# A change to a kernel

A Trainium2 kernel in raw Bass. Each change is traced through the code before it is run; then its result is given, and at the end why.

## The inputs

From the reference program:

~~~python
kernel_name = 'mk_decoder_postln_d1_seqx_r4_4f60dd'
~~~

The reference program's inputs, by name, type and shape:

~~~text
x: float32 [4, 512, 256]
ctx_1024: float32 [4, 512, 256]
L0_attn_q_w: float32 [256, 256]
L0_attn_k_w: float32 [256, 256]
L0_attn_v_w: float32 [256, 256]
L0_attn_b_w: float32 [4, 256]
L0_attn_convq_w: float32 [256, 4]
L0_attn_convk_w: float32 [256, 4]
L0_attn_convv_w: float32 [256, 4]
L0_attn_fir_s: float32 [4, 64, 3]
L0_attn_fir_l: float32 [4, 64, 31]
L0_attn_fir_wd: float32 [4, 64, 64]
L0_attn_g1_w: float32 [512, 316]
L0_attn_g1_b: float32 [512]
L0_attn_g2_w: float32 [20, 512]
L0_attn_g2_b: float32 [20]
L0_attn_value_bias: float32 [4]
L0_attn_log_temp: float32 [4]
L0_attn_floor_logit: float32 [4]
L0_attn_onorm_w: float32 [64]
L0_attn_o_w: float32 [256, 256]
L0_xattn_Wq: float32 [256, 256]
L0_xattn_bq: float32 [256]
L0_xattn_Wk: float32 [256, 256]
L0_xattn_bk: float32 [256]
L0_xattn_Wv: float32 [256, 256]
L0_xattn_bv: float32 [256]
L0_xattn_Wo: float32 [256, 256]
L0_xattn_bo: float32 [256]
L0_ffn_w_gate: int32 [768, 256]
L0_ffn_w_up: int32 [768, 256]
L0_ffn_w_down: int32 [256, 768]
~~~

## The kernel

This version passes the check below. Parts that the changes do not touch are left out, as marked.

~~~python
from contextlib import ExitStack
import numpy as np
import concourse.bass as bass
from concourse import mybir
F32 = mybir.dt.float32
I32 = mybir.dt.int32
BF16 = mybir.dt.bfloat16
ALU = mybir.AluOpType
ACT = mybir.ActivationFunctionType
AX = mybir.AxisListType
P = 128
B, L, D = 4, 512, 256
H, DK = 4, 64
KT = D // P
TT = L // P
BT = B * TT
NJ = L // DK
CONV_K, FIR_S, FIR_L, FIR_W = 4, 3, 31, 64
LEVELS = 6
GH = 2 * D
NG = 5
HID = 768
MF = HID // P
XH, XD = 16, 16
TOPK = 6
PIECE = 8
NPIECE = D // PIECE
TOEP_BUFS = 4
# ... lines 29 to 35 stand in the diff
    c["ident"] = np.eye(P)
    row, col = i[:, None] % DK, i[None, :] % DK
    c["above"] = (row < col)
    c["mask_upper"] = (i[None, :] >= i[:, None])
    c["level0"] = -((row % 2 == 1) & (col == row - 1)).astype(float)
    c["ident2"] = (row == col)
# ... lines 42 to 47 left out
    heads = np.zeros((P, KT, COLS + 12))
    for m in range(KT):
        heads[i, m, 12 + 2 * m + i // DK] = 1.0
    c["heads"] = heads
# ... lines 52 to 74 left out
    def __init__(self, sem, per_round, base=0):
        self.sem, self.n, self.base = sem, per_round, base
    def at(self, rnd, k):
        return rnd * self.n + (self.base + k)
    def two_before(self, rnd):
        return rnd * self.n + (self.base - self.n)
def carve(arena, sizes, at=0):
    out = {}
    for name, shape in sizes.items():
        n = int(np.prod(shape))
        v = arena[:, at:at + n]
        if len(shape) == 2:
            v = v.rearrange("p (a b) -> p a b", a=shape[0])
        elif len(shape) == 3:
            v = v.rearrange("p (a b c) -> p a b c", a=shape[0], b=shape[1])
        elif len(shape) == 4:
            v = v.rearrange("p (a b c d) -> p a b c d", a=shape[0], b=shape[1], c=shape[2])
        out[name] = v
        at += n
    assert at <= arena.shape[1], (at, arena.shape)
    return out
def over_last(ap, n):
    return ap.unsqueeze(len(ap.shape)).broadcast_to(list(ap.shape) + [n])
def over_tiles(ap, n):
    return ap.unsqueeze(1).broadcast_to([ap.shape[0], n] + list(ap.shape[1:]))
def norm_statistics(dve, scratch, b, x, buf, sig, summed):
# ... lines 101 to 109 left out
    v.tensor_scalar(buf["ve"], buf["mv"][:, :, 1], 1e-5, None, ALU.add).then_inc(sig["ln_st"].sem, 1)
# ... lines 111 to 115 left out
def layer(nc, dr, out):
    ctx = ExitStack()
    with ctx:
        def sb(name, shape, dt=F32):
            return ctx.enter_context(nc.sbuf_tensor(name, shape, dt))
        def signals(stage, names, free, pair=False):
            return {n: Signal(nc.alloc_semaphore(name=f"{n}_{stage}"), k, (k * pair + 1) if n in free else 0)
# ... lines 123 to 125 left out
        banks = ctx.enter_context(nc.psum_tensor("bank", [P, 8, 512], F32))
        bank = [banks[:, i, :] for i in range(8)]
# ... lines 128 to 130 left out
        arena = sb("arena", [P, 30624])
# ... lines 132 to 134 left out
        ident = const["ident"]
# ... lines 136 to 141 left out
        qkv_w = sb("qkv_w", [P, KT, 3 * D])
# ... lines 143 to 153 left out
        conv_w = sb("conv_w", [P, 6, CONV_K])
# ... lines 155 to 165 left out
        g2_bias = sb("g2_bias", [P, NG * H])
        gate_par = sb("gate_par", [P, 3, H])
        inv_temp = sb("inv_temp", [P, H])
        inv_temp5 = sb("inv_temp5", [P, H, NG])
        floor = sb("floor", [P, H])
        keep = sb("keep", [P, H])
# ... lines 172 to 175 left out
        loaded = Signal(ctx.enter_context(nc.semaphore("loaded")), 0)
        ready = Signal(ctx.enter_context(nc.semaphore("ready")), 0)
        scratch = sb("scratch", [P, 1])[:]
        n_loads = [0]
        WL = B * NJ * D
        filtered = arena[:, 0:WL].rearrange("p (f t c) -> p f t c", f=2, c=D)
        SHORT, DELTA, PLAIN, WIDE, LONG = range(NG)
        TOEP = 2 * DK * PIECE
        toep = [arena[:, WL + i * TOEP:WL + (i + 1) * TOEP].rearrange("p (f c) -> p f c", c=PIECE) for i in range(TOEP_BUFS)]
        A2 = carve(arena, {
            "xT": (KT, L), "kq": (2, 4, L), "k_tok": (2, TT, D), "v_sc": (TT, D),
# ... lines 187 to 190 left out
            at=WL + TOEP_BUFS * TOEP)
        s2 = signals(2, {
            "xT_in": 16, "proj": 4, "tap_last": 4, "conv": 12, "silu": 4, "squares": 2, "beta_mm": 1, "beta_rows": 1, "beta_rows_out": 1, "ssq_mm": 1, "q_rows": 1, "q_rows_out": 1,
# ... lines 194 to 199 left out
        toep_in = [ctx.enter_context(nc.semaphore(f"toep_in{i}")) for i in range(TOEP_BUFS)]
        heads = const["heads"][:, :].rearrange("p (m c) -> p m c", m=KT)
        by_token = lambda x: x.rearrange("p (t c) -> p t c", t=TT)
        def load_keys_xT(sp, b):
            sp.dma_start(A2["xT"], dr["xT"][b].rearrange("(k p) t -> p k t", p=P)).then_inc(s2["xT_in"].sem, 16)
        def load_toep(sp, piece):
            i = piece % TOEP_BUFS
            for f in range(2):
# ... lines 208 to 215 stand in the diff
            "sums_out": 1, "pads": 0}, ())
        def tap_one(nc, acc, src, m, j):
# ... lines 218 to 224 stand in the diff
                def load_xT(b):
                    sp.dma_start(A1[b % 2]["xT"], dr["xT"][b].rearrange("(k p) t -> p k t", p=P))\
                        .then_inc(s1[f"xT_in{b % 2}"].sem, 16)
                def load(dst, src):
                    sp.dma_start(dst, src).then_inc(loaded.sem, 16)
                    n_loads[0] += 1
                load_xT(0)
                sp.dma_start(qkv_w[:], dr["qkv_wT"].rearrange("(k p) n -> p k n", p=P)).then_inc(first_loaded.sem, 16)
                sp.dma_start(conv_w[:], dr["conv_w"].rearrange("(m p) j -> p m j", p=P)).then_inc(first_loaded.sem, 16)
                sp.dma_start(short_w[:], dr["fir_s"].rearrange("(k p) j -> p k j", p=P)).then_inc(first_loaded.sem, 16)
                sp.dma_start(ident[:], dr["c_ident"]).then_inc(first_loaded.sem, 16)
                load_xT(1)
                for n in const:
                    if n != "ident":
                        load(const[n][:], dr["c_" + n])
                sp.wait_ge(s1["pads"].sem, PADS)
# ... lines 241 to 243 left out
                load(g2_w[:, :, 0:NG * H], dr["g2_wT"].rearrange("(k p) n -> p k n", p=P))
# ... lines 245 to 250 left out
                load(g2_bias[:], dr["g2_b"].partition_broadcast(P))
                load(gate_par[:, :, :].rearrange("p a h -> p (a h)"), dr["gate_par"].partition_broadcast(P))
                for b in range(2, B):
                    sp.wait_ge(s1["proj"].sem, s1["proj"].at(b - 2, 2))
                    load_xT(b)
                load_keys_xT(sp, 0)
                for n in range(TOEP_BUFS):
# ... lines 258 to 330 stand in the diff
                act.wait_ge(first_loaded.sem, 16 * 4)
                def taps_last(b):
                    for m in range(KT):
# ... lines 334 to 352 stand in the diff
                def v_out(b):
# ... lines 354 to 398 stand in the diff
                dve.wait_ge(first_loaded.sem, 16 * 4)
                dve.wait_ge(s1["pads"].sem, PADS)
                def conv(b):
                    for m in range(KT):
                        for j in range(1, CONV_K):
                            if j == 1:
# ... lines 405 to 418 stand in the diff
                                continue
# ... lines 420 to 444 stand in the diff
                g.memset(half_exp[:, 1, :], 0.5).then_inc(s1["pads"].sem, 1)
        A3 = []
        for u in range(2):
            a3 = carve(arena, {
                "xT": (KT, L), "statT": (L,),
                "hdnT": (GH // P, L), "lgr": (P,), "lg": (TT, H, NG), "mx": (TT, H), "w": (TT, H, NG),
                "sq_b": (1024,), "x": (TT, D), "pv": (TT, D), "ps": (TT, D), "pd": (TT, D), "onT": (KT, L), "ssh": (TT * H,),
# ... lines 452 to 461 left out
        def load_turned_rows(sp, b):
            sp.dma_start(A3[b % 2]["xT"], dr["xT"][b].rearrange("(k p) t -> p k t", p=P)).then_inc(s3[f"xT3_in{b % 2}"].sem, 16)
# ... lines 464 to 489 left out
        def branch(n, b):
            t = bass.ds(b * TT, TT)
            src = {SHORT: short[:, t, :], DELTA: delta[:, t, :], PLAIN: v_tiles[:, t, 1, :],
# ... lines 493 to 510 left out
        with nc.Block() as block:
# ... lines 512 to 533 left out
            def _(pe):
# ... lines 535 to 539 left out
                def project(b, m):
                    if m == 0:
                        pe.wait_ge(s2["xT_in"].sem, s2["xT_in"].at(b, 16))
                    if m >= 2:
                        pe.wait_ge(s2["conv"].sem, s2["conv"].at(b, 3 * (m - 1)))
                    elif b:
                        pe.wait_ge(s2["attn_out"].sem, s2["attn_out"].at(b - 1, 4))
                    for k in range(KT):
                        i = mm(proj_bank(m)[:], qkv_w[:, k, m * P:(m + 1) * P], A2["xT"][:, k, :],
                               start=(k == 0), stop=(k == KT - 1))
                    i.then_inc(s2["proj"].sem, 1)
                def beta(b):
                    pe.wait_ge(s2["conv"].sem, s2["conv"].at(b, 9))
# ... lines 553 to 584 left out
                    pe.wait_ge(s2["silu"].sem, s2["silu"].at(b, 2))
# ... lines 586 to 636 left out
                        pe.wait_ge(s2["silu"].sem, s2["silu"].at(b, 4))
# ... lines 638 to 765 left out
                def outputs(b, t):
# ... lines 767 to 777 left out
                    for h in range(H):
                        i = mm(bank[O_BANK][:, col + h * DK:col + (h + 1) * DK], A2["atT"][:, t, h % 2, h // 2, :],
                               A2["U"][:, h * DK:(h + 1) * DK], start=(t == 0 and h == 0), stop=(h == H - 1),
                               skip_group_check=True)
# ... lines 782 to 790 left out
                        pe.wait_ge(s2["conv"].sem, s2["conv"].at(b + 1, 12))
# ... lines 792 to 853 left out
            def _(act):
                a = nc.scalar.activation
                def square(j):
# ... lines 857 to 867 left out
                    a(squares_of(j), rows_of_job(j), ACT.Square).then_inc(s2["squared"].sem, 1)
                def tap_last(b, m):
                    act.wait_ge(s2["proj"].sem, s2["proj"].at(b, m + 1))
                    a(kq_of(b)[:, m, :], proj_bank(m)[:], ACT.Copy, scale=conv_w[:, m, CONV_K - 1:CONV_K])\
                        .then_inc(s2["tap_last"].sem, 1)
                def silu(b, m):
                    act.wait_ge(s2["conv"].sem, s2["conv"].at(b, 3 * m + 3))
                    a(kq_of(b)[:, m, :], kq_of(b)[:, m, :], ACT.Silu).then_inc(s2["silu"].sem, 1)
                def filter_out(n, first=False):
# ... lines 877 to 879 left out
                    nc.scalar.copy(A2["fir_s"], fir_bank(n)[:, 0:D].rearrange("p (g t) -> p g t", g=4)[:, :, ::-1])\
                        .then_inc(s2["windows_out"].sem, 1)
                def tokens_out(n):
                    act.wait_ge(s2["turn_mm"].sem, n + 1)
                    nc.scalar.copy(filtered[:, :, :, n * PIECE:(n + 1) * PIECE].rearrange("p f t c -> p f c t"),
                                   fir_bank(n)[:, D:2 * D].rearrange("p (f c t) -> p f c t", f=2, c=PIECE))\
                        .then_inc(s2["fir_out"].sem, 1)
                def beta_rows_out(b):
                    act.wait_ge(s2["beta_rows"].sem, s2["beta_rows"].at(b, 1))
                    nc.scalar.copy(A2["R"][:, 0:P], bank[KS_BANK][:, 0:P]).then_inc(s2["beta_rows_out"].sem, 1)
# ... lines 890 to 895 stand in the diff
                        nc.scalar.copy(tok_of(b)[:, 2 * i2:2 * i2 + 2, :],
                                       turn_bank(i2)[:].rearrange("p (t c) -> p t c", t=2)).then_inc(s2["k_out"].sem, 1)
                def q_squares(b):
                    for m in range(KT):
                        act.wait_ge(s2["silu"].sem, s2["silu"].at(b, m + 3))
                        a(A2["sq"][:, m, :], qT_of(b)[:, m, :], ACT.Square).then_inc(s2["squares"].sem, 1)
                def k_back_out(b, *parts):
                    for i2 in parts:
                        act.wait_ge(s2["k_back"].sem, s2["k_back"].at(b, i2 + 1))
                        nc.scalar.copy(kT_of(b)[:, :, i2 * D:(i2 + 1) * D], bank[i2][:].rearrange("p (k c) -> p k c", k=KT))\
                            .then_inc(s2["kT_out"].sem, 1)
                def cross_out(b, th):
# ... lines 908 to 910 left out
                    nc.scalar.copy(A2["cross"][0:DK, 2 * th:2 * th + 2, :, :, :].rearrange("p t e k c -> p t e (k c)"),
# ... lines 912 to 935 left out
                def u_out(b, t):
                    act.wait_ge(s2["u_mm"].sem, s2["u_mm"].at(b, t + 1))
                    nc.scalar.copy(A2["U"], bank[KS_BANK][:, D:2 * D]).then_inc(s2["u_out"].sem, 1)
# ... lines 939 to 973 left out
                silu(0, 0)
                tap_last(0, 2)
                filter_out(1)
                silu(0, 1)
                tap_last(0, 3)
                filter_out(2)
# ... lines 980 to 985 stand in the diff
                q_squares(0)
                filter_out(4)
                filter_out(5)
                k_back_out(0, 0, 1)
                filter_out(6)
# ... lines 991 to 998 left out
            def _(dve):
                v = nc.vector
                def conv(b, m):
                    for j in range(1, CONV_K):
                        if j == 1:
                            dve.wait_ge(s2["tap_last"].sem, s2["tap_last"].at(b, m + 1))
                        else:
                            dve.wait_ge(s2["conv"].sem, s2["conv"].at(b, 3 * m + j - 1))
                        tap_one(nc, kq_of(b)[:, m, :], proj_bank(m), m, j).then_inc(s2["conv"].sem, 1)
# ... lines 1008 to 1015 left out
                def k_factors(b):
# ... lines 1017 to 1019 left out
                    v.tensor_scalar(A2["ss"][:, 16:32], A2["th"], 0.5, 0.5, ALU.mult, ALU.add).then_inc(s2["beta_out"].sem, 1)
                    dve.wait_ge(s2["c_steps"].sem, s2["c_steps"].at(b, 2))
                    v.tensor_scalar(A2["ks"], A2["ks"], 1e-6, None, ALU.add).then_inc(s2["c_steps"].sem, 1)
# ... lines 1023 to 1030 left out
                def q_sums(b):
                    dve.wait_ge(s2["ssq_mm"].sem, s2["ssq_mm"].at(b, 1))
                    v.tensor_scalar(A2["ss"][:, 0:16].rearrange("p (t h) -> p t h", t=TT), by_token(turn_bank(0)[:, P:2 * P])[:, :, 0:H], 1e-6, None,
                                    ALU.add).then_inc(s2["ss_eps"].sem, 1)
# ... lines 1035 to 1039 left out
                def gram_masks(b, th):
# ... lines 1041 to 1052 left out
                    v.tensor_tensor(x, x, over_tiles(const["ident2"][:], 4), ALU.add).then_inc(s2["x_out"].sem, 1)
# ... lines 1054 to 1122 left out
                    v.tensor_tensor(A2["S"][:, (t + 1) % 2, :, :], bank[S_BANK][:, 0:D].rearrange("p (k c) -> p k c", k=KT),
                                    over_tiles(const["blocks"][:], KT), ALU.mult).then_inc(s2["s_out"].sem, 1)
# ... lines 1125 to 1300 left out
        with nc.Block() as block:
# ... lines 1302 to 1330 left out
            def _(pe):
# ... lines 1332 to 1391 left out
                def project(b):
                    pe.wait_ge(s3["oT_out"].sem, s3["oT_out"].at(b, 2))
                    pe.wait_ge(s3["st_out"].sem, s3["st_out"].at(min(b + 2, B - 1), 1))
                    for t in range(TT):
                        for k in range(KT):
                            i = mm(y_bank(t // 2)[:, (t % 2) * D:(t % 2 + 1) * D], A3[b % 2]["onT"][:, k, t * P:(t + 1) * P],
                                   ow_w[:, k, :], start=(k == 0), stop=(k == KT - 1))
                        if t % 2:
                            i.then_inc(s3["y_mm"].sem, 1)
# ... lines 1401 to 1560 left out
            def _(act):
# ... lines 1562 to 1590 left out
                def norm_out(b):
                    act.wait_ge(s3["nm_out"].sem, s3["nm_out"].at(b, 1))
                    for t in range(TT):
                        a(delta[:, b * TT + t, :], A3[b % 2]["xr"][:, t, :], ACT.Identity, bias=A3[b % 2]["nm"][:, t:t + 1],
                          scale=A3[b % 2]["rs"][:, t:t + 1]).then_inc(s3["x1_out"].sem, 1)
# ... lines 1596 to 1615 left out
                def v_out(b):
                    spectrum_out(b, "v", lambda i: KVF[b][:, 2 * i:2 * i + 2, D:2 * D])
                def evens_out(p):
                    act.wait_ge(s4["corr_mm"].sem, s4["corr_mm"].at(p, 1))
                    nc.scalar.copy(A4["Es"][rows_of(p), :], bank[CORR_BANK][rows_of(p), 0:HALF]).then_inc(s4["es_out"].sem, 1)
                def exps(p):
                    act.wait_ge(s4["top"].sem, s4["top"].at(p, 3))
                    r = rows_of(p)
                    a(A4["ex"][r, :], A4["co"][r, 0:L], ACT.Exp, bias=A4["nb"][r, :], scale=1.0 / XD).then_inc(s4["exps"].sem, 1)
                    a(A4["e6"][r, :], A4["m8"][r, 0:TOPK], ACT.Exp, bias=A4["nb"][r, :], scale=1.0 / XD,
                      accum_out=A4["s6"][r, :]).then_inc(s4["exps"].sem, 1)
                def output_out(b):
                    for m in range(KT):
                        act.wait_ge(s4["ot_mm"].sem, s4["ot_mm"].at(b, m + 1))
                        nc.scalar.copy(eb_of(b)[:, m, :], ot_bank(b, m)[:, 0:HALF]).then_inc(s4["eb_out"].sem, 1)
                def norm4_out(b):
                    act.wait_ge(s4["nm_out"].sem, s4["nm_out"].at(b, 1))
                    for t in range(TT):
                        a(short[:, b * TT + t, :], xr_of(b)[:, t, :], ACT.Identity, bias=A4["nm"][:, b, t:t + 1],
                          scale=A4["rs"][:, b, t:t + 1]).then_inc(s4["x2_out"].sem, 1)
                def ffn_weights():
                    act.wait_ge(ffn_in.sem, 16 * 3)
                    for w, src in ((wg, ffn[0]), (wu, ffn[1])):
                        nc.scalar.copy(w.rearrange("p k n -> p (k n)"), src.bitcast(I32)).then_inc(ffn_ready.sem, 1)
                    act.wait_ge(ffn_ready.sem, 1)
                    nc.scalar.copy(wd.rearrange("p k n -> p (k n)"), ffn[2].bitcast(I32)).then_inc(ffn_ready.sem, 1)
                roots()
                statistics_out(0)
                a(A3[0]["sq_b"].rearrange("p (t h c) -> p t h c", t=TT, h=H), branch(DELTA, B - 1), ACT.Square).then_inc(s3["last_sq"].sem, 1)
# ... lines 1645 to 1685 left out
                v_out(2)
# ... lines 1687 to 1690 left out
                v_out(3)
# ... lines 1692 to 1694 left out
                exps(1)
                ffn_weights()
                output_out(2)
                output_out(3)
                for b in range(B):
                    norm4_out(b)
# ... lines 1701 to 1706 stand in the diff
                    for x in early(1):
                        v.tensor_scalar(x, x, 1.0 / DK, 1e-8, ALU.mult, ALU.max).then_inc(s3["small"].sem, 1)
                def last_delta():
                    v.tensor_reduce(late_of(0), branch(DELTA, B - 1), AX.X, ALU.add).then_inc(s3["last_red"].sem, 1)
                    v.tensor_reduce(late_of(2), branch(DELTA, B - 1), AX.X, ALU.max,
                                    apply_absolute_value=True).then_inc(s3["last_red"].sem, 1)
                    dve.wait_ge(s3["last_sq"].sem, 1)
                    v.tensor_reduce(late_of(1), A3[0]["sq_b"].rearrange("p (t h c) -> p t h c", t=TT, h=H), AX.X, ALU.add)\
# ... lines 1715 to 1720 left out
                def softmax_before(b):
# ... lines 1722 to 1724 left out
                    v.tensor_tensor(flat(lg), by_token(bank[LG_BANK][:, P:2 * P])[:, :, 0:NG * H],
                                    over_tiles(g2_bias[:], TT), ALU.add).then_inc(s3["lg_pre"].sem, 1)
# ... lines 1727 to 1732 left out
                    v.tensor_tensor(groups(lg), groups(lg), over_last(mx, NG), ALU.subtract).then_inc(s3["lg_pre"].sem, 1)
                def softmax_after(b):
# ... lines 1735 to 1737 left out
                    v.tensor_reduce(mx, groups(lg), AX.X, ALU.add).then_inc(s3["lg_post"].sem, 1)
# ... lines 1739 to 1741 left out
                    v.tensor_tensor(A3[u]["mx"], A3[u]["mx"], over_tiles(keep[:], TT), ALU.mult).then_inc(s3["lg_post"].sem, 1)
                    dve.wait_ge(s3["lg_post"].sem, s3["lg_post"].at(b, 3))
                    v.tensor_tensor(groups(w), groups(lg), over_last(mx, NG), ALU.mult).then_inc(s3["lg_post"].sem, 1)
# ... lines 1745 to 1759 left out
                def weigh_rest(b):
# ... lines 1761 to 1767 left out
                    v.tensor_tensor(A3[u]["ps"], A3[u]["ps"], A3[u]["pd"], ALU.add).then_inc(s3["p_sd"].sem, 1)
                def head_sums(b):
                    u = b % 2
                    for i2 in range(2):
                        dve.wait_ge(s3["mix_sq"].sem, s3["mix_sq"].at(b, i2 + 1))
                        v.tensor_reduce(A3[u]["ssh"][:, i2 * 8:i2 * 8 + 8],
                                        A3[u]["sq_b"][:, i2 * 2 * D:(i2 + 1) * 2 * D].rearrange("p (g c) -> p g c", c=DK),
                                        AX.X, ALU.add).then_inc(s3["mix_ss"].sem, 1)
                        dve.wait_ge(s3["mix_ss"].sem, s3["mix_ss"].at(b, 2 * i2 + 1))
                        ss = A3[u]["ssh"][:, i2 * 8:i2 * 8 + 8]
                        v.tensor_scalar(ss, ss, 1.0 / DK, 1e-5, ALU.mult, ALU.add).then_inc(s3["mix_ss"].sem, 1)
                def head_norm(b):
                    u = b % 2
                    for i2 in range(2):
                        dve.wait_ge(s3["r_head"].sem, s3["r_head"].at(b, i2 + 1))
                        v.tensor_tensor(A3[u]["on"][:, 2 * i2:2 * i2 + 2, :].rearrange("p t (h c) -> p (t h) c", h=H),
                                        mix_bank(i2)[:].rearrange("p (g c) -> p g c", c=DK),
                                        over_last(A3[u]["rh"][:, i2 * 8:i2 * 8 + 8], DK), ALU.mult).then_inc(s3["o_norm"].sem, 1)
                def residual(b):
                    u = b % 2
                    dve.wait_ge(s3[f"x3_in{u}"].sem, s3[f"x3_in{u}"].at(b // 2, 16))
                    for i2 in range(2):
                        dve.wait_ge(s3["y_mm"].sem, s3["y_mm"].at(b, i2 + 1))
                        v.tensor_tensor(A3[u]["xr"][:, 2 * i2:2 * i2 + 2, :], A3[u]["x"][:, 2 * i2:2 * i2 + 2, :],
                                        y_bank(i2)[:].rearrange("p (t c) -> p t c", t=2), ALU.add).then_inc(s3["res"].sem, 1)
# ... lines 1793 to 1798 left out
                def sums(b):
# ... lines 1800 to 1839 left out
                def best(p):
# ... lines 1841 to 1844 left out
                    v.tensor_tensor(A4["co"][r, 0:HALF], es, od, ALU.add).then_inc(s4["co_out"].sem, 1)
                    v.tensor_tensor(A4["co"][r, HALF:L], es, od, ALU.subtract).then_inc(s4["co_out"].sem, 1)
                    dve.wait_ge(s4["co_out"].sem, s4["co_out"].at(p, 2))
                    v.memset(scratch, 0.0)
                    v.max(A4["m8"][r, :], A4["co"][r, 0:L]).then_inc(s4["top"].sem, 1)
# ... lines 1850 to 1864 left out
                    v.tensor_tensor(A4["aeo"][r, 0:HALF], lo, hi, ALU.add).then_inc(s4["a_steps"].sem, 1)
                    v.tensor_tensor(A4["aeo"][r, HALF:L], lo, hi, ALU.subtract).then_inc(s4["a_steps"].sem, 1)
# ... lines 1867 to 1871 left out
                def delays_out(p):
                    dve.wait_ge(s4["af_mm"].sem, s4["af_mm"].at(p, 1))
                    af = bank[TURN4_BANK][:, 4 * PW:4 * PW + 8 * XH].rearrange("p (e ri u h) -> p e ri u h", e=2, ri=2, u=2)
                    a1, a2, a3 = (af_of(p, n) for n in range(3))
                    mask = lambda x: x.unsqueeze(2).broadcast_to([P, 2, 2, XH])
                    v.tensor_copy(a1, af[:, :, 0, :, :]).then_inc(s4["af"].sem, 1)
# ... lines 1878 to 1883 left out
                    v.tensor_tensor(a3, t1, t2, ALU.add).then_inc(s4["af"].sem, 1)
                def weighted(b):
                    p, pr = b // 2, pr_of(b)
                    a1, a2, a3 = (over_last(af_of(p, n)[:, :, b % 2, :], XD) for n in range(3))
# ... lines 1888 to 1895 left out
                    v.tensor_tensor(hd(pr[:, 0]), hd(spectra(b, "vr")), a1, ALU.mult).then_inc(s4["of_prod"].sem, 1)
# ... lines 1897 to 1902 left out
                    v.tensor_tensor(of_of(b)[:, 1::2, :], pr[:, 2], pr[:, 3], ALU.add).then_inc(s4["of"].sem, 1)
                def output_sum(b):
                    for m in range(KT):
                        dve.wait_ge(s4["eb_out"].sem, s4["eb_out"].at(b, m + 1))
                        eb, od = eb_of(b)[:, m, :], ot_bank(b, m)[:, HALF:L]
                        v.tensor_tensor(ot_of(b)[:, m, 0:HALF], eb, od, ALU.add).then_inc(s4["ot_out"].sem, 1)
                        v.tensor_tensor(ot_of(b)[:, m, HALF:L], eb, od, ALU.subtract).then_inc(s4["ot_out"].sem, 1)
                def residual4(b):
# ... lines 1911 to 1913 left out
                    for i2 in range(2):
                        dve.wait_ge(s4["y4_mm"].sem, s4["y4_mm"].at(b, i2 + 1))
                        v.tensor_tensor(xr_of(b)[:, 2 * i2:2 * i2 + 2, :], x1_of(b)[:, 2 * i2:2 * i2 + 2, :],
                                        y4_bank(b, i2)[:].rearrange("p (t c) -> p t c", t=2), ALU.add)\
                            .then_inc(s4["res4"].sem, 1)
                def norms(b):
                    norm_statistics(dve, scratch, b, xr_of(b), ln_of(b), s4, "res4")
                def shift4(b):
# ... lines 1922 to 1927 stand in the diff
                softmax_after(0)
                weigh_first(0)
                weigh_rest(0)
                for b in range(B):
                    if b:
# ... lines 1933 to 1942 left out
                    head_sums(b)
# ... lines 1944 to 1987 left out
            def _(pool):
# ... lines 1989 to 2002 left out
                def ctx_sums(b):
# ... lines 2004 to 2007 left out
                    g.tensor_tensor(ceo[:, 0, :, :], c[:, 0:2, :], c[:, 2:4, :], ALU.add).then_inc(s4["ceo"].sem, 1)
                    g.tensor_tensor(ceo[:, 1, :, :], c[:, 0:2, :], c[:, 2:4, :], ALU.subtract).then_inc(s4["ceo"].sem, 1)
                def with_bias(b):
                    pool.wait_ge(s4["xeo"].sem, s4["xeo"].at(b, 2))
                    g.tensor_tensor(x1_of(b), x1_of(b), over_tiles(xo_b[:], TT), ALU.add).then_inc(s4["x1b_out"].sem, 1)
# ... lines 2013 to 2048 left out
        with nc.Block() as block:
# ... lines 2050 to 2057 left out
            def _(pe):
# ... lines 2059 to 2077 left out
                def down(b, m):
# ... lines 2079 to 2081 left out
                    for t in range(TT):
                        for j, part in enumerate(("h_lo", "h_mid", "h_hi")):
                            i = mm(bank[6 + t // 2][:, (t % 2) * D:(t % 2 + 1) * D], parts[b % 2][part][:, m, t * P:(t + 1) * P],
                                   wd[:, m, :], start=(m == 0 and j == 0 and t % 2 == 0), stop=(m == MF - 1 and j == 2),
                                   skip_group_check=True)
# ... lines 2087 to 2235 left out
~~~

## The check

Each version is built for the chip and then run in the instruction-level simulator with its race detector on. The run must end, and the outputs must be finite and agree with the reference within bounds. A version can fail by a data race, a semaphore race, a deadlock, NaN or inf, wrong values, a read of memory that it has not written, or a refusal by the build. The simulator fills memory that was never written with NaN and refuses most reads of bytes that still belong to an earlier tile.

## Change 1, to the kernel above

~~~diff
--- before.py
+++ after.py
@@ -29,7 +29,7 @@
 HALF = L // 2
 BIG = 3.0e38
 COLS = 32
-PADS = 8
+PADS = 12
 def shape_constants():
     i = np.arange(P)
     c = {}
@@ -208,8 +208,10 @@
                 src = dr[("toep_w", "toep_l")[f]][piece]
                 src = bass.AP(src.tensor, src.offset, [[PIECE, P], [1, DK * PIECE]])
                 sp.dma_start(toep[i][:, f * DK:(f + 1) * DK, :].rearrange("p f c -> p (f c)"), src).then_inc(toep_in[i], 16)
-        A1 = [carve(arena, {"xT": (KT, L), "acc": (KT, L), "vT": (KT, DK + L), "sh": (KT, L), "v_sq": (KT, L), "sh_sq": (KT, L),
-                            "rows": (P,)}, at=WL + TOEP_BUFS * TOEP + KT * L + u * 6500) for u in range(2)]
+        at1 = WL + TOEP_BUFS * TOEP + KT * L
+        A1 = [carve(arena, {"xT": (KT, L), "acc": (KT, L), "sh": (KT, L), "v_sq": (KT, L), "sh_sq": (KT, L), "rows": (P,)},
+                    at=at1 + u * 5248) for u in range(2)]
+        vT = [carve(arena, {"vT": (KT, DK + L)}, at=at1 + 2 * 5248 + b * KT * (DK + L))["vT"] for b in range(B)]
         s1 = signals(1, {
             "xT_in0": 16, "xT_in1": 16, "proj": 2, "tap_last": 2, "conv": 6, "silu": 2, "v_turned": 4, "sh_turned": 2,
             "v_out": 4, "sh_out": 2, "sh_conv": 6, "v_squared": 2, "sh_squared": 2, "sums": 1, "rows_out": 1, "rows_turned": 1,
@@ -218,7 +220,7 @@
             return nc.vector.scalar_tensor_tensor(out=acc[:, j:L], in0=src[:, 0:L - j],
                                                   scalar=conv_w[:, m, CONV_K - 1 - j:CONV_K - j], in1=acc[:, j:L],
                                                   op0=ALU.mult, op1=ALU.add)
-        pairs = [(2 * p, 2 * p + 1) for p in range(B // 2)]
+        v_bank, sums_bank = (lambda n: bank[n % 3]), bank[3]
         with nc.Block() as block:
             @block.sync
             def _(sp):
@@ -258,73 +260,80 @@
                     load_toep(sp, n)
             @block.tensor
             def _(pe):
-                pair_bank = lambda b, m: bank[2 * (b % 2) + m]
-                short_bank = lambda b, i2: bank[4 + 2 * (b % 2) + i2]
-                sums_bank = lambda b: bank[4 + 2 * (b % 2)]
-                def project(b):
-                    pe.wait_ge(s1[f"xT_in{b % 2}"].sem, s1[f"xT_in{b % 2}"].at(b // 2, 16))
-                    if b >= 2:
-                        pe.wait_ge(s1["conv"].sem, s1["conv"].at(b - 2, 6))
-                    for m in range(KT):
-                        for k in range(KT):
-                            i = nc.tensor.matmul(pair_bank(b, m)[:], qkv_w[:, k, (m + 4) * P:(m + 5) * P], A1[b % 2]["xT"][:, k, :],
-                                                 start=(k == 0), stop=(k == KT - 1))
-                        i.then_inc(s1["proj"].sem, 1)
+                turned_bank = lambda w: bank[4 + w % 2]
+                def project(n):
+                    b, m = n // KT, n % KT
+                    if m == 0:
+                        pe.wait_ge(s1[f"xT_in{b % 2}"].sem, s1[f"xT_in{b % 2}"].at(b // 2, 16))
+                    if n >= 3:
+                        pe.wait_ge(s1["conv"].sem, 3 * (n - 2))
+                    for k in range(KT):
+                        i = nc.tensor.matmul(v_bank(n)[:], qkv_w[:, k, (m + 4) * P:(m + 5) * P], A1[b % 2]["xT"][:, k, :],
+                                             start=(k == 0), stop=(k == KT - 1))
+                    i.then_inc(s1["proj"].sem, 1)
                 def turn_v(b):
                     pe.wait_ge(s1["silu"].sem, s1["silu"].at(b, 2))
-                    if b >= 2:
-                        pe.wait_ge(s1["sums_out"].sem, s1["sums_out"].at(b - b % 2 - 1, 1))
                     for w in range(4):
-                        if b:
-                            pe.wait_ge(s1["v_out"].sem, s1["v_out"].at(b - 1, w + 1))
+                        if b or w >= 2:
+                            pe.wait_ge(s1["v_out"].sem, 4 * b + w - 1)
                         for j in range(2):
                             for k in range(KT):
                                 c = (2 * w + j) * DK
-                                i = nc.tensor.transpose(bank[4 + w][:, j * D + k * P:j * D + (k + 1) * P],
-                                                        A1[b % 2]["vT"][:, k, c:c + P], ident[:])
+                                i = nc.tensor.transpose(turned_bank(w)[:, j * D + k * P:j * D + (k + 1) * P],
+                                                        vT[b][:, k, c:c + P], ident[:])
                         i.then_inc(s1["v_turned"].sem, 1)
                 def turn_short(b):
                     pe.wait_ge(s1["sh_conv"].sem, s1["sh_conv"].at(b, 6))
-                    pe.wait_ge(s1["v_out"].sem, s1["v_out"].at(b - b % 2 + 1, 4))
                     for i2 in range(2):
+                        if b:
+                            pe.wait_ge(s1["sh_out"].sem, s1["sh_out"].at(b - 1, i2 + 1))
                         for t in range(2):
                             for k in range(KT):
-                                i = nc.tensor.transpose(short_bank(b, i2)[:, t * D + k * P:t * D + (k + 1) * P],
+                                i = nc.tensor.transpose(bank[6 + i2][:, t * D + k * P:t * D + (k + 1) * P],
                                                         A1[b % 2]["sh"][:, k, (2 * i2 + t) * P:(2 * i2 + t + 1) * P], ident[:])
                         i.then_inc(s1["sh_turned"].sem, 1)
                 def head_sums(b):
-                    pe.wait_ge(loaded.sem, 16 * n_loads[0])
+                    if b == 0:
+                        pe.wait_ge(loaded.sem, 16 * n_loads[0])
                     pe.wait_ge(s1["v_squared"].sem, s1["v_squared"].at(b, 2))
                     pe.wait_ge(s1["sh_squared"].sem, s1["sh_squared"].at(b, 2))
-                    pe.wait_ge(s1["sh_out"].sem, s1["sh_out"].at(b, 1))
+                    if b:
+                        pe.wait_ge(s1["sums_out"].sem, s1["sums_out"].at(b - 1, 1))
                     a1 = A1[b % 2]
-                    rows = (a1["sh"], a1["sh_sq"], a1["vT"][:, :, DK:], a1["v_sq"])
+                    rows = (a1["sh"], a1["sh_sq"], vT[b][:, :, DK:], a1["v_sq"])
                     for j in range(4):
                         for m in range(KT):
                             for t in range(TT):
-                                i = nc.tensor.matmul(sums_bank(b)[COLS * t:COLS * (t + 1), 0:P], heads[:, m, 12 - 4 * j:12 - 4 * j + COLS],
+                                i = nc.tensor.matmul(sums_bank[COLS * t:COLS * (t + 1), 0:P], heads[:, m, 12 - 4 * j:12 - 4 * j + COLS],
                                                      rows[j][:, m, t * P:(t + 1) * P], start=(j == 0 and m == 0),
                                                      stop=(j == 3 and m == KT - 1))
                     i.then_inc(s1["sums"].sem, 1)
                 def turn_sums(b):
                     pe.wait_ge(s1["rows_out"].sem, s1["rows_out"].at(b, 1))
-                    nc.tensor.transpose(sums_bank(b)[:, P:2 * P], A1[b % 2]["rows"], ident[:]).then_inc(s1["rows_turned"].sem, 1)
+                    nc.tensor.transpose(sums_bank[:, P:2 * P], A1[b % 2]["rows"], ident[:]).then_inc(s1["rows_turned"].sem, 1)
                 pe.wait_ge(first_loaded.sem, 16 * 4)
                 pe.wait_ge(s1["pads"].sem, PADS)
-                project(0)
-                project(1)
-                for b0, b1 in pairs:
-                    turn_v(b0)
-                    turn_v(b1)
-                    if b1 + 2 < B:
-                        project(b0 + 2)
-                        project(b1 + 2)
-                    turn_short(b0)
-                    head_sums(b0)
-                    turn_short(b1)
-                    head_sums(b1)
-                    turn_sums(b0)
-                    turn_sums(b1)
+                for n in range(5):
+                    project(n)
+                turn_v(0)
+                project(5)
+                turn_v(1)
+                project(6)
+                turn_short(0)
+                head_sums(0)
+                turn_short(1)
+                project(7)
+                turn_sums(0)
+                head_sums(1)
+                turn_v(2)
+                turn_sums(1)
+                turn_v(3)
+                turn_short(2)
+                head_sums(2)
+                turn_sums(2)
+                turn_short(3)
+                head_sums(3)
+                turn_sums(3)
             @block.scalar
             def _(act):
                 a = nc.scalar.activation
@@ -334,19 +343,21 @@
                         act.wait_ge(s1["proj"].sem, s1["proj"].at(b, m + 1))
                         if b >= 2:
                             act.wait_ge(s1["silu"].sem, s1["silu"].at(b - 2, 2))
-                        a(A1[b % 2]["acc"][:, m, :], bank[2 * (b % 2) + m][:], ACT.Copy, scale=conv_w[:, m + 4, CONV_K - 1:CONV_K])\
+                        a(A1[b % 2]["acc"][:, m, :], v_bank(KT * b + m)[:], ACT.Copy, scale=conv_w[:, m + 4, CONV_K - 1:CONV_K])\
                             .then_inc(s1["tap_last"].sem, 1)
                 def silus(b):
+                    for m in range(KT):
+                        act.wait_ge(s1["conv"].sem, s1["conv"].at(b, 3 * m + 3))
+                        a(vT[b][:, m, DK:], A1[b % 2]["acc"][:, m, :], ACT.Silu).then_inc(s1["silu"].sem, 1)
+                def v_squares(b):
                     if b >= 2:
                         act.wait_ge(s1["sums"].sem, s1["sums"].at(b - 2, 1))
                     for m in range(KT):
-                        act.wait_ge(s1["conv"].sem, s1["conv"].at(b, 3 * m + 3))
-                        a(A1[b % 2]["vT"][:, m, DK:], A1[b % 2]["acc"][:, m, :], ACT.Silu).then_inc(s1["silu"].sem, 1)
-                def v_squares(b):
-                    for m in range(KT):
                         act.wait_ge(s1["silu"].sem, s1["silu"].at(b, m + 1))
-                        a(A1[b % 2]["v_sq"][:, m, :], A1[b % 2]["vT"][:, m, DK:], ACT.Square).then_inc(s1["v_squared"].sem, 1)
+                        a(A1[b % 2]["v_sq"][:, m, :], vT[b][:, m, DK:], ACT.Square).then_inc(s1["v_squared"].sem, 1)
                 def short_squares(b):
+                    if b >= 2:
+                        act.wait_ge(s1["sums"].sem, s1["sums"].at(b - 2, 1))
                     for m in range(KT):
                         act.wait_ge(s1["sh_conv"].sem, s1["sh_conv"].at(b, 3 * m + 3))
                         a(A1[b % 2]["sh_sq"][:, m, :], A1[b % 2]["sh"][:, m, :], ACT.Square).then_inc(s1["sh_squared"].sem, 1)
@@ -354,45 +365,54 @@
                     for w in range(4):
                         act.wait_ge(s1["v_turned"].sem, s1["v_turned"].at(b, w + 1))
                         nc.scalar.copy(v_win[:, b * NJ + 2 * w:b * NJ + 2 * w + 2, :],
-                                       bank[4 + w][:].rearrange("p (t c) -> p t c", t=2)).then_inc(s1["v_out"].sem, 1)
+                                       bank[4 + w % 2][:].rearrange("p (t c) -> p t c", t=2)).then_inc(s1["v_out"].sem, 1)
                 def short_out(b):
                     for i2 in range(2):
                         act.wait_ge(s1["sh_turned"].sem, s1["sh_turned"].at(b, i2 + 1))
                         nc.scalar.copy(short[:, b * TT + 2 * i2:b * TT + 2 * i2 + 2, :],
-                                       bank[4 + 2 * (b % 2) + i2][:].rearrange("p (t c) -> p t c", t=2)).then_inc(s1["sh_out"].sem, 1)
+                                       bank[6 + i2][:].rearrange("p (t c) -> p t c", t=2)).then_inc(s1["sh_out"].sem, 1)
                 def rows_out(b):
                     act.wait_ge(s1["sums"].sem, s1["sums"].at(b, 1))
-                    nc.scalar.copy(A1[b % 2]["rows"], bank[4 + 2 * (b % 2)][:, 0:P]).then_inc(s1["rows_out"].sem, 1)
+                    if b >= 2:
+                        act.wait_ge(s1["rows_turned"].sem, s1["rows_turned"].at(b - 2, 1))
+                    nc.scalar.copy(A1[b % 2]["rows"], sums_bank[:, 0:P]).then_inc(s1["rows_out"].sem, 1)
                 def sums_out(b):
                     act.wait_ge(s1["rows_turned"].sem, s1["rows_turned"].at(b, 1))
                     nc.scalar.copy(stats[:, b * TT:(b + 1) * TT, SHORT:PLAIN + 1:2, 0:2, :].rearrange("p t n s h -> p t n (s h)"),
-                                   by_token(bank[4 + 2 * (b % 2)][:, P:2 * P])[:, :, 0:16].rearrange("p t (n c) -> p t n c", n=2))\
+                                   by_token(sums_bank[:, P:2 * P])[:, :, 0:16].rearrange("p t (n c) -> p t n c", n=2))\
                         .then_inc(s1["sums_out"].sem, 1)
-                def gate_constants():
-                    act.wait_ge(loaded.sem, 16 * n_loads[0])
-                    a(inv_temp[:], gate_par[:, 1, :], ACT.Exp, scale=-1.0).then_inc(ready.sem, 1)
-                    a(floor[:], gate_par[:, 2, :], ACT.Tanh, scale=0.5).then_inc(ready.sem, 1)
                 taps_last(0)
                 taps_last(1)
-                for b0, b1 in pairs:
-                    silus(b0)
-                    v_out(b0)
-                    silus(b1)
-                    v_out(b1)
-                    if b1 + 2 < B:
-                        taps_last(b0 + 2)
-                        taps_last(b1 + 2)
-                        gate_constants()
-                    v_squares(b0)
-                    short_squares(b0)
-                    short_out(b0)
-                    v_squares(b1)
-                    short_squares(b1)
-                    short_out(b1)
-                    rows_out(b0)
-                    rows_out(b1)
-                    sums_out(b0)
-                    sums_out(b1)
+                silus(0)
+                v_out(0)
+                silus(1)
+                taps_last(2)
+                v_out(1)
+                v_squares(0)
+                short_squares(0)
+                short_out(0)
+                v_squares(1)
+                taps_last(3)
+                rows_out(0)
+                short_squares(1)
+                sums_out(0)
+                short_out(1)
+                silus(2)
+                v_out(2)
+                rows_out(1)
+                silus(3)
+                sums_out(1)
+                v_out(3)
+                v_squares(2)
+                v_squares(3)
+                short_squares(2)
+                short_out(2)
+                rows_out(2)
+                sums_out(2)
+                short_squares(3)
+                short_out(3)
+                rows_out(3)
+                sums_out(3)
             @block.vector
             def _(dve):
                 v = nc.vector
@@ -405,14 +425,14 @@
                                 dve.wait_ge(s1["tap_last"].sem, s1["tap_last"].at(b, m + 1))
                             else:
                                 dve.wait_ge(s1["conv"].sem, s1["conv"].at(b, 3 * m + j - 1))
-                            tap_one(nc, A1[b % 2]["acc"][:, m, :], bank[2 * (b % 2) + m], m + 4, j).then_inc(s1["conv"].sem, 1)
+                            tap_one(nc, A1[b % 2]["acc"][:, m, :], v_bank(KT * b + m), m + 4, j).then_inc(s1["conv"].sem, 1)
                 def short_conv(b):
                     dve.wait_ge(s1["silu"].sem, s1["silu"].at(b, 2))
                     if b >= 2:
                         dve.wait_ge(s1["sums"].sem, s1["sums"].at(b - 2, 1))
                     for k in range(KT):
                         for j in range(FIR_S):
-                            src = A1[b % 2]["vT"][:, k, DK - j:DK - j + L]
+                            src = vT[b][:, k, DK - j:DK - j + L]
                             w = short_w[:, k, FIR_S - 1 - j:FIR_S - j]
                             if j == 0:
                                 v.tensor_scalar(A1[b % 2]["sh"][:, k, :], src, w, None, ALU.mult).then_inc(s1["sh_conv"].sem, 1)
@@ -420,25 +440,17 @@
                             dve.wait_ge(s1["sh_conv"].sem, s1["sh_conv"].at(b, FIR_S * k + j))
                             v.scalar_tensor_tensor(out=A1[b % 2]["sh"][:, k, :], in0=src, scalar=w, in1=A1[b % 2]["sh"][:, k, :],
                                                    op0=ALU.mult, op1=ALU.add).then_inc(s1["sh_conv"].sem, 1)
-                for b0, b1 in pairs:
-                    conv(b0)
-                    conv(b1)
-                    short_conv(b0)
-                    short_conv(b1)
-                dve.wait_ge(loaded.sem, 16 * n_loads[0])
-                dve.wait_ge(ready.sem, 2)
-                v.tensor_copy(inv_temp5[:], over_last(inv_temp[:], NG)).then_inc(ready.sem, 1)
-                v.tensor_scalar(floor[:], floor[:], 0.5, 0.5, ALU.mult, ALU.add).then_inc(ready.sem, 1)
-                dve.wait_ge(ready.sem, 4)
-                v.tensor_scalar(keep[:], floor[:], -4.0, 1.0, ALU.mult, ALU.add).then_inc(ready.sem, 1)
-                g2b = g2_bias[:].rearrange("p (h g) -> p h g", g=NG)
-                v.tensor_tensor(g2b[:, :, NG - 1], g2b[:, :, NG - 1], gate_par[:, 0, :], ALU.add).then_inc(ready.sem, 1)
+                for b in (0, 2):
+                    conv(b)
+                    conv(b + 1)
+                    short_conv(b)
+                    short_conv(b + 1)
             @block.gpsimd
             def _(pool):
                 g = nc.gpsimd
-                for u in range(2):
-                    g.memset(A1[u]["vT"][:, 0, 0:DK], 0.0).then_inc(s1["pads"].sem, 1)
-                    g.memset(A1[u]["vT"][:, 1, 0:DK], 0.0).then_inc(s1["pads"].sem, 1)
+                for b in range(B):
+                    g.memset(vT[b][:, 0, 0:DK], 0.0).then_inc(s1["pads"].sem, 1)
+                    g.memset(vT[b][:, 1, 0:DK], 0.0).then_inc(s1["pads"].sem, 1)
                 g.memset(beta_w[:], 0.0).then_inc(s1["pads"].sem, 1)
                 g.memset(g2_w[:], 0.0).then_inc(s1["pads"].sem, 1)
                 g.memset(half_exp[:, 0, :], -0.5).then_inc(s1["pads"].sem, 1)
@@ -890,6 +902,10 @@
                 def beta_tanh(b):
                     act.wait_ge(s2["beta_mm"].sem, s2["beta_mm"].at(b, 1))
                     a(A2["th"].rearrange("p (t h) -> p t h", t=TT), by_token(bank[KS_BANK][:, P:2 * P])[:, :, 0:H], ACT.Tanh, scale=0.5).then_inc(s2["beta_th"].sem, 1)
+                def gate_constants():
+                    act.wait_ge(loaded.sem, 16 * n_loads[0])
+                    a(inv_temp[:], gate_par[:, 1, :], ACT.Exp, scale=-1.0).then_inc(ready.sem, 1)
+                    a(floor[:], gate_par[:, 2, :], ACT.Tanh, scale=0.5).then_inc(ready.sem, 1)
                 def k_tokens(b):
                     for i2 in range(2):
                         act.wait_ge(s2["k_turned"].sem, s2["k_turned"].at(b, i2 + 1))
@@ -980,6 +996,7 @@
                 beta_rows_out(0)
                 k_tokens(0)
                 beta_tanh(0)
+                gate_constants()
                 silu(0, 2)
                 filter_out(3)
                 silu(0, 3)
@@ -1701,6 +1718,15 @@
             @block.vector
             def _(dve):
                 v = nc.vector
+                def gate_factors():
+                    dve.wait_ge(loaded.sem, 16 * n_loads[0])
+                    dve.wait_ge(ready.sem, 2)
+                    v.tensor_copy(inv_temp5[:], over_last(inv_temp[:], NG)).then_inc(ready.sem, 1)
+                    v.tensor_scalar(floor[:], floor[:], 0.5, 0.5, ALU.mult, ALU.add).then_inc(ready.sem, 1)
+                    dve.wait_ge(ready.sem, 4)
+                    v.tensor_scalar(keep[:], floor[:], -4.0, 1.0, ALU.mult, ALU.add).then_inc(ready.sem, 1)
+                    g2b = g2_bias[:].rearrange("p (h g) -> p h g", g=NG)
+                    v.tensor_tensor(g2b[:, :, NG - 1], g2b[:, :, NG - 1], gate_par[:, 0, :], ALU.add).then_inc(ready.sem, 1)
                 def small():
                     for x in early(0):
                         v.tensor_scalar(x, x, 1.0 / DK, None, ALU.mult).then_inc(s3["small"].sem, 1)
@@ -1922,6 +1948,7 @@
                     dve.wait_ge(s4["ln_rs"].sem, s4["ln_rs"].at(b, 1))
                     v.scalar_tensor_tensor(out=A4["nm"][:, b, :], in0=ln_of(b)["mv"][:, :, 0], scalar=-1.0, in1=A4["rs"][:, b, :],
                                            op0=ALU.mult, op1=ALU.mult).then_inc(s4["nm_out"].sem, 1)
+                gate_factors()
                 small()
                 last_delta()
                 softmax_before(0)
~~~

### Trace

1. The diff, in order.
 - PADS goes from 8 to 12.
 - A1 loses vT and takes stride 5248. vT becomes one arena view per batch.
 - `pairs` is replaced by v_bank (banks 0-2) and sums_bank (bank 3).
 - PE: project is per half-batch n. turn_v uses banks 4/5 and turn_short banks 6/7. head_sums and turn_sums use bank 3, and the call order is new.
 - ACT: new bank numbers, split waits, new order. gate_constants leaves block 1.
 - DVE: new bank and vT names; the constant work leaves. Pool: eight vT memsets.
 - Block 2 ACT gains gate_constants (inv_temp, floor, ready). Block 3 DVE gains gate_factors at its head.

2. Space. WL = 4*8*256 = 8192, the toep buffers take 4*1024, and KT*L = 1024, so at1 = 13312. One A1 set is 5*1024+128 = 5248, and two reach 23808. Four vT of 2*576 = 1152 end at 28416, below 30624. A2 starts at 12288 and its xT ends at 13312, so `load_keys_xT(sp, 0)` stays clear of A1, and toep occupies 8192-12288. Nothing overlaps.

3. Pads. Pool increments 4*2 for vT plus beta_w, g2_w and two for half_exp, which is 12 = PADS. PE, DVE and SP wait for all of it. ACT writes only columns DK onward. The last turn_v window, c=448, ends at 576, the view's width. Every vT byte read is written.

4. Projection banks. `pe.wait_ge(s1["conv"].sem, 3 * (n - 2))`: n=3 waits 3 (conv of n=0 done, bank 0), n=5 waits 9 (n=2, bank 2), n=7 waits 15 (n=4, bank 1). Is ACT's tap read also covered? The first DVE tap on that bank waits on tap_last, so conv carries it. ACT and DVE both address `v_bank(KT * b + m)`, the same index. Covered.

5. Input buffers. project(4) waits xT_in0 = 32 and project(6) waits xT_in1 = 32. SP reloads after proj 2 and proj 4, when the previous readers of that buffer have completed.

6. Turn banks. turn_v waits `4 * b + w - 1`. For b=0, w=2 needs v_out 1 and w=3 needs 2. For b=1, w=0 needs 3 (bank 4's user w=2 of batch 0) and w=1 needs 4. For b=3, w=3 needs 14, which is w=1 of the same batch. Each names the last copy out of that bank. turn_short(b) waits sh_out 2(b-1)+i2+1, the last copy from bank 6+i2.

7. Sums bank. The old sh_out wait in head_sums is gone; does anything still need it? Short tokens now sit in 6/7 and sums in 3, so no. head_sums(b) waits sums_out b, and that copy follows rows_turned b, which follows rows_out b. No PE write meets an ACT read in bank 3. The four t blocks start at partitions 0, 32, 64 and 96; the Trainium skill's PSUM page gives each quadrant its own cleared region, so `start` per t remains sound.

8. SBUF reuse. acc: taps_last(2) waits silu 2 and taps_last(3) waits 4. v_sq and sh_sq: both square functions wait sums b-1. sh: short_conv waits sums b-1; head_sums had itself waited for sh_squared, and turn_short precedes it on PE, whose matmuls complete in order. rows: rows_out(2) waits rows_turned 1. silus no longer waits for sums, but vT[b] is written once per batch, so no earlier reader exists.

9. Can the queues block each other? First part:
 - PE project 0-3 needs conv 3, and project(4) conv 6, both from taps_last(0).
 - turn_v(0) needs silu 2; ACT gives it after proj 4. v_out(0) interleaves with it.
 - project(5) needs conv 9; turn_v(1) needs silu 4, issued before ACT's taps_last(2), whose proj 6 is already queued ahead on PE.
 - project(6), turn_short(0) and head_sums(0) need conv 12, sh_conv 6 and both squares of batch 0. ACT issues those squares before short_out(0).

10. Middle part. turn_short(1) needs sh_conv 12 and sh_out 2. project(7) needs conv 15: DVE reaches conv(2) after short_conv(1), with tap_last 5 already issued. ACT's taps_last(3) waits proj 8, so it follows project(7) without holding it. Then rows_out(0), turn_sums(0), short_squares(1), sums_out(0) and head_sums(1) chain forwards. turn_v(2) needs silu 6 and v_out 7, behind short_out(1) only. rows_out(1) needs sums 2, and turn_sums(1) follows it.

11. Last part. silus(3) needs conv 24, which DVE produces before short_conv(2). turn_v(3) and v_out(3) alternate. v_squares(2) and (3) need sums 1 and 2, both past. short_conv(3) needs silu 8 and sums 2. turn_short(2), head_sums(2), rows_out(2), turn_sums(2), sums_out(2) come in order, and batch 3 repeats them. No cycle appears.

12. Constants. n_loads is final when block 1 has been traced, so block 2's `loaded` threshold is reachable. ACT raises ready to 2 in block 2. gate_factors waits 2, adds two, waits 4, then reads floor for keep. Source tensors are separate SBUF tensors, not arena.

13. The last ready increments (to 6) are not waited for in the printed lines, and the g2_bias update now shares a block with softmax_before(0), which reads g2_bias. Is that a same-engine read after write? The Trainium skill's VectorE page says the drain alone does not make such a pair safe, but one intervening DVE op did remove the stale read. Between them lie small()'s scalings and three last_delta reductions. The tail of last_delta and the three lines before the softmax add are left out, so whether a wait on a later DVE semaphore orders the pair for the detector cannot be read. keep's printed reader is further on: after DVE's lg_post reduction it multiplies mx, with more left-out lines between.

14. `pairs` has no remaining use in the printed lines. All new operands are forms already used on the same engines.

15. Weighing. Bank rotation, buffer reuse and queue order all close by count. The riskiest new access is softmax_before(0)'s read of g2_bias; the printed work of small() and last_delta() separates it from the write, but the explicit ordering wait is not visible. The forecast is a pass, with a data race there as the leading alternative.

Verdict before the run: it passes the check (chance of passing: 80 in 100).

### Result

The version passed the check.

## Why change 1 passed

A near version failed with a data race:

~~~text
PsumBankConflict: PSUM bank conflict (core 0): Activation READ(bank) and the earlier PE WRITE(bank) both use PSUM bank 3, partitions 0-31, and nothing orders them: the earlier instruction is PE instruction #106 and engine Activation is only synchronized with PE instructions through #97.
Prior Instruction I-228 :  PE Matmult out=[dt.float32@bank_set+1792:[[4096, 32], [1, 128]]] in=[dt.float32@arena_set+22656:[[30624, 128], [1, 128]], dt.float32@c_heads_set+8:[[88, 128], [1, 32]]] start_tensor_calc=False stop_tensor_calc=False tile_size=(128, 32) tile_position=(0, 0) 
[cut]
~~~

From that version to this one (the hunks that bear on the fault; one other is left out):

~~~diff
--- before.py
+++ after.py
@@ -299,6 +298,6 @@
                     pe.wait_ge(s1["v_squared"].sem, s1["v_squared"].at(b, 2))
                     pe.wait_ge(s1["sh_squared"].sem, s1["sh_squared"].at(b, 2))
-                    if b >= 2:
-                        pe.wait_ge(s1["rows_out"].sem, s1["rows_out"].at(b - 2, 1))
+                    if b:
+                        pe.wait_ge(s1["sums_out"].sem, s1["sums_out"].at(b - 1, 1))
                     a1 = A1[b % 2]
                     rows = (a1["sh"], a1["sh_sq"], vT[b][:, :, DK:], a1["v_sq"])
@@ -306,13 +305,11 @@
                         for m in range(KT):
                             for t in range(TT):
-                                i = nc.tensor.matmul(sums_at(b)[COLS * t:COLS * (t + 1), 0:P], heads[:, m, 12 - 4 * j:12 - 4 * j + COLS],
+                                i = nc.tensor.matmul(sums_bank[COLS * t:COLS * (t + 1), 0:P], heads[:, m, 12 - 4 * j:12 - 4 * j + COLS],
                                                      rows[j][:, m, t * P:(t + 1) * P], start=(j == 0 and m == 0),
-                                                     stop=(j == 3 and m == KT - 1), skip_group_check=True)
+                                                     stop=(j == 3 and m == KT - 1))
                     i.then_inc(s1["sums"].sem, 1)
                 def turn_sums(b):
                     pe.wait_ge(s1["rows_out"].sem, s1["rows_out"].at(b, 1))
-                    if b >= 2:
-                        pe.wait_ge(s1["sums_out"].sem, s1["sums_out"].at(b - 2, 1))
-                    nc.tensor.transpose(sums_at(b)[:, P:2 * P], A1[b % 2]["rows"], ident[:]).then_inc(s1["rows_turned"].sem, 1)
+                    nc.tensor.transpose(sums_bank[:, P:2 * P], A1[b % 2]["rows"], ident[:]).then_inc(s1["rows_turned"].sem, 1)
                 pe.wait_ge(first_loaded.sem, 16 * 4)
                 pe.wait_ge(s1["pads"].sem, PADS)
@@ -379,9 +376,9 @@
                     if b >= 2:
                         act.wait_ge(s1["rows_turned"].sem, s1["rows_turned"].at(b - 2, 1))
-                    nc.scalar.copy(A1[b % 2]["rows"], sums_bank[:, (b % 2) * D:(b % 2) * D + P]).then_inc(s1["rows_out"].sem, 1)
+                    nc.scalar.copy(A1[b % 2]["rows"], sums_bank[:, 0:P]).then_inc(s1["rows_out"].sem, 1)
                 def sums_out(b):
                     act.wait_ge(s1["rows_turned"].sem, s1["rows_turned"].at(b, 1))
                     nc.scalar.copy(stats[:, b * TT:(b + 1) * TT, SHORT:PLAIN + 1:2, 0:2, :].rearrange("p t n s h -> p t n (s h)"),
-                                   by_token(sums_bank[:, (b % 2) * D + P:(b % 2 + 1) * D])[:, :, 0:16].rearrange("p t (n c) -> p t n c", n=2))\
+                                   by_token(sums_bank[:, P:2 * P])[:, :, 0:16].rearrange("p t (n c) -> p t n c", n=2))\
                         .then_inc(s1["sums_out"].sem, 1)
                 taps_last(0)
@@ -397,13 +394,13 @@
                 v_squares(1)
                 taps_last(3)
+                rows_out(0)
                 short_squares(1)
+                sums_out(0)
                 short_out(1)
-                rows_out(0)
                 silus(2)
-                sums_out(0)
+                v_out(2)
                 rows_out(1)
-                v_out(2)
+                silus(3)
                 sums_out(1)
-                silus(3)
                 v_out(3)
                 v_squares(2)
~~~

The change puts the per-head sums of all four batches in one bank, `bank[3]`, written by PE and read by ACT. That bank is where it could most easily have broken. In the passing version `head_sums(b)` waits `s1["sums_out"].at(b - 1, 1)`. `sums_out(b - 1)` is ACT's last read of the bank for that batch; it waits `rows_turned`, whose transpose waits `rows_out`. So the first matmul of batch b starts after every ACT access of batch b-1 has completed.

The near version split the bank into column halves through `sums_at(b)`, and for the bank its `head_sums(b)` waited only on `rows_out` of b-2, from b=2 on. Its `head_sums(1)` could write columns 256-383 while ACT still read columns 128-255 for batch 0. The message shows this: a PE matmult at offset 1792, which is 3*512+256, so batch parity 1 of bank 3, partitions 0-31, against an ACT read, with ACT synchronized with PE only through #97. The ACT read is batch 0's `sums_out`: PE instruction #97 is the transpose of `turn_sums(0)`, which `sums_out(0)` waits for and which itself waited for `rows_out(0)`.

The deciding rule is in the Trainium skill's PSUM page: two engines may not touch the same bank and quadrant at once, disjoint columns included. The moved `rows_out(0)` and `sums_out(0)` now come before `short_out(1)` on ACT, so the stricter wait in `head_sums(1)` is met earlier.

The trace in hindsight. Step 7 decided it: it names the `sums_out` wait and derives that no PE write meets an ACT read in bank 3, the very pair that failed in the near version. Steps 4 and 6 recount correctly for banks 0-2 and 4-7.

Step 9 holds as well: `project(5)` raises proj to 6 and precedes `turn_v(1)` on PE, and ACT reaches `silus(0)` only after `taps_last(1)`, which needs proj 4. 

Step 13 rested on left-out lines. The pass settles its `g2_bias` and `keep` doubt for the simulator only; on the chip it stays not run.

To carry over. When several batches come to share one PSUM bank between PE and ACT, check that each new PE write waits for ACT's last read anywhere in that bank and quadrant, since separate columns do not separate the accesses.
